# A change to a kernel

A Trainium2 kernel in Tile for eight cores. Each change is traced through the code before it is run; then its result is given, and at the end why.

## The reference

~~~python
import numpy as np
import jax
import jax.numpy as jnp
def _softmax(x, axis=-1):
    return jax.nn.softmax(x, axis=axis)
def _gelu(x):
    return jax.nn.gelu(x, approximate=True)
def _silu(x):
    return jax.nn.silu(x)
def _sigmoid(x):
    return jax.nn.sigmoid(x)
def _layernorm(x, axis=-1, eps=1e-05):
    m = jnp.mean(x, axis=axis, keepdims=True)
    v = jnp.var(x, axis=axis, keepdims=True)
    return (x - m) / jnp.sqrt(v + eps)
def _scatter_add(tgt, idx, src, axis=0):
    return tgt.at[idx].add(src)
def _segment_sum(src, seg, n):
    return jax.ops.segment_sum(src, seg, n)
kernel_name = 'mk_adaln_d1_jaxref_r4_66d669'
def setup_float32(seed: int=0):
    np.random.seed(seed)
    _w = jnp.asarray
    def _L0_attn_setup():
        import jax, jax.numpy as jnp
        import numpy as np
        H = 16
        E = 256
        D = E // H
        M = 256
        EPS = 1e-12
        key = jax.random.key(0)
        ks = jax.random.split(key, 12)
        s = 0.02
        B, S = (8, 256)
        return {'hidden_states': jax.random.normal(ks[0], (B, S, E), jnp.float32), 'Wq': jax.random.normal(ks[1], (E, E), jnp.float32) * s, 'bq': jnp.zeros((E,), jnp.float32), 'Wk': jax.random.normal(ks[2], (E, E), jnp.float32) * s, 'bk': jnp.zeros((E,), jnp.float32), 'Wv': jax.random.normal(ks[3], (E, E), jnp.float32) * s, 'bv': jnp.zeros((E,), jnp.float32), 'dist_emb': jax.random.normal(ks[4], (2 * M - 1, D), jnp.float32) * s, 'Wo': jax.random.normal(ks[5], (E, E), jnp.float32) * s, 'bo': jnp.zeros((E,), jnp.float32), 'ln_gamma': jnp.ones((E,), jnp.float32), 'ln_beta': jnp.zeros((E,), jnp.float32)}
    _L0_attn_in = _L0_attn_setup()
    def _L0_ffn_setup():
        import jax, jax.numpy as jnp
        import numpy as np
        B, T, D_IN, D_OUT = (4, 512, 256, 256)
        N_EXPERTS, N_ACTIVE = (8, 2)
        key = jax.random.key(0)
        k1, k2, k3, k4, k5 = jax.random.split(key, 5)
        s_in = 1.0 / np.sqrt(D_IN)
        x = jax.random.normal(k1, (B, T, D_IN), dtype=jnp.float32)
        w_router = jax.random.uniform(k2, (N_EXPERTS, D_IN), jnp.float32, -s_in, s_in)
        b_router = jax.random.uniform(k3, (N_EXPERTS,), jnp.float32, -s_in, s_in)
        w_experts = jax.random.uniform(k4, (N_EXPERTS, D_OUT, D_IN), jnp.float32, -s_in, s_in)
        b_experts = jax.random.uniform(k5, (N_EXPERTS, D_OUT), jnp.float32, -s_in, s_in)
        return {'x': x, 'w_router': w_router, 'b_router': b_router, 'w_experts': w_experts, 'b_experts': b_experts}
    _L0_ffn_in = _L0_ffn_setup()
    _L0_c = _w((lambda *s: np.random.randn(*s).astype(np.float32) * 0.05)(16, 256))
    _L0_wmod = _w((lambda *s: np.random.randn(*s).astype(np.float32) * 0.05)(256, 6 * 256) * 256 ** (-0.5))
    _d = {'L0_attn_hidden_states': _L0_attn_in['hidden_states'], 'L0_attn_Wq': _L0_attn_in['Wq'], 'L0_attn_bq': _L0_attn_in['bq'], 'L0_attn_Wk': _L0_attn_in['Wk'], 'L0_attn_bk': _L0_attn_in['bk'], 'L0_attn_Wv': _L0_attn_in['Wv'], 'L0_attn_bv': _L0_attn_in['bv'], 'L0_attn_dist_emb': _L0_attn_in['dist_emb'], 'L0_attn_Wo': _L0_attn_in['Wo'], 'L0_attn_bo': _L0_attn_in['bo'], 'L0_attn_ln_gamma': _L0_attn_in['ln_gamma'], 'L0_attn_ln_beta': _L0_attn_in['ln_beta'], 'L0_ffn_w_router': _L0_ffn_in['w_router'], 'L0_ffn_b_router': _L0_ffn_in['b_router'], 'L0_ffn_w_experts': _L0_ffn_in['w_experts'], 'L0_ffn_b_experts': _L0_ffn_in['b_experts'], 'L0_c': _L0_c, 'L0_wmod': _L0_wmod}
    _x0 = _d['L0_attn_hidden_states']
    _d['L0_attn_hidden_states'] = jax.random.normal(jax.random.fold_in(jax.random.key(0), 1), (16, 512, 256), dtype=_x0.dtype)
    del _x0
    return _d
def reference_float32(L0_attn_hidden_states, L0_attn_Wq, L0_attn_bq, L0_attn_Wk, L0_attn_bk, L0_attn_Wv, L0_attn_bv, L0_attn_dist_emb, L0_attn_Wo, L0_attn_bo, L0_attn_ln_gamma, L0_attn_ln_beta, L0_ffn_w_router, L0_ffn_b_router, L0_ffn_w_experts, L0_ffn_b_experts, L0_c, L0_wmod):
    def _L0_attn_ref(hidden_states, Wq, bq, Wk, bk, Wv, bv, dist_emb, Wo, bo, ln_gamma, ln_beta):
        import jax, jax.numpy as jnp
        import numpy as np
        H = 16
        E = 256
        D = E // H
        M = 256
        EPS = 1e-12
        B, S, _ = hidden_states.shape
        def heads(x):
            return x.reshape(B, S, H, D).transpose(0, 2, 1, 3)
        q = heads(hidden_states @ Wq + bq)
        k = heads(hidden_states @ Wk + bk)
        v = heads(hidden_states @ Wv + bv)
        scores = jnp.einsum('bhqd,bhkd->bhqk', q, k)
        pos_l = jnp.arange(S)[:, None]
        pos_r = jnp.arange(S)[None, :]
        dist_idx = pos_l - pos_r + M - 1
        pos_emb = dist_emb[dist_idx]
        rel_q = jnp.einsum('bhld,lrd->bhlr', q, pos_emb)
        rel_k = jnp.einsum('bhrd,lrd->bhlr', k, pos_emb)
        scores = (scores + rel_q + rel_k) / jnp.sqrt(jnp.asarray(D, scores.dtype))
        probs = jax.nn.softmax(scores, axis=-1)
        ctx = jnp.einsum('bhqk,bhkd->bhqd', probs, v)
        ctx = ctx.transpose(0, 2, 1, 3).reshape(B, S, E)
        h = ctx @ Wo + bo + hidden_states
        mu = jnp.mean(h, axis=-1, keepdims=True)
        var = jnp.mean(jnp.square(h - mu), axis=-1, keepdims=True)
        out = (h - mu) * jax.lax.rsqrt(var + EPS) * ln_gamma + ln_beta
        return out
    def _L0_ffn_ref(x, w_router, b_router, w_experts, b_experts):
        import jax, jax.numpy as jnp
        import numpy as np
        B, T, D_IN, D_OUT = (4, 512, 256, 256)
        N_EXPERTS, N_ACTIVE = (8, 2)
        gamma = jax.nn.softmax(jnp.einsum('btd,ed->bte', x, w_router) + b_router, axis=-1)
        _, expert_ids = jax.lax.top_k(gamma, N_ACTIVE)
        mask = (expert_ids[..., None] == jnp.arange(N_EXPERTS)).any(axis=-2)
        y_all = jnp.einsum('btd,eod->bteo', x, w_experts) + b_experts
        y = jnp.einsum('bte,bteo->bto', mask.astype(x.dtype), y_all)
        return y
    x = L0_attn_hidden_states
    mod = (_silu(L0_c) @ L0_wmod).reshape(L0_c.shape[0], 6, 1, -1)
    sa, ca, ga, sb, cb, gb = (mod[:, 0], mod[:, 1], mod[:, 2], mod[:, 3], mod[:, 4], mod[:, 5])
    ga = (2 * (ga >= 0) - 1) * jnp.maximum(jnp.abs(ga), 0.25)
    gb = (2 * (gb >= 0) - 1) * jnp.maximum(jnp.abs(gb), 0.25)
    h = _layernorm(x, axis=-1) * (1 + ca) + sa
    x = x + ga * _L0_attn_ref(h, L0_attn_Wq, L0_attn_bq, L0_attn_Wk, L0_attn_bk, L0_attn_Wv, L0_attn_bv, L0_attn_dist_emb, L0_attn_Wo, L0_attn_bo, L0_attn_ln_gamma, L0_attn_ln_beta)
    h = _layernorm(x, axis=-1) * (1 + cb) + sb
    x = x + gb * _L0_ffn_ref(h, L0_ffn_w_router, L0_ffn_b_router, L0_ffn_w_experts, L0_ffn_b_experts)
    return x
_drawn_inputs = setup_float32
def setup_float32(seed=0):
    import zlib
    import numpy as np
    out = dict(_drawn_inputs(seed))
    spreads = {'L0_attn_bq': (0.0, 0.8),
     'L0_attn_bk': (0.0, 2.0),
     'L0_attn_bv': (0.0, 0.38),
     'L0_attn_bo': (0.0, 0.308),
     'L0_attn_ln_gamma': (1.0, 0.2),
     'L0_attn_ln_beta': (0.0, 0.1)}
    factors = {'L0_attn_Wq': 8.0,
     'L0_attn_Wk': 8.0,
     'L0_attn_Wv': 7.136,
     'L0_attn_dist_emb': 8.0,
     'L0_attn_Wo': 3.45,
     'L0_ffn_b_experts': 4.674}
    for name, (base, spread) in spreads.items():
        noise = np.random.default_rng([zlib.crc32(name.encode()), seed]).standard_normal(out[name].shape)
        drawn = base * np.exp(spread * noise) if base else spread * noise
        out[name] = jnp.asarray(drawn.astype(out[name].dtype))
    for name, factor in factors.items():
        out[name] = (out[name] * factor).astype(out[name].dtype)
    return out
def setup_inputs():
    return {k: jnp.asarray(v).astype(jnp.bfloat16) for k, v in setup_float32(0).items()}
def reference(**inputs):
    out = reference_float32(**{k: v.astype(jnp.float32) for k, v in inputs.items()})
    return jax.tree.map(lambda v: v.astype(jnp.bfloat16), out)
~~~

## The kernel

This version passes the check below. Parts that the changes do not touch are left out, as marked.

~~~python
from contextlib import ExitStack
import concourse.bass as bass
from concourse import mybir
from concourse.kernels.custom_comms.mesh import tile_mesh_allgather_device
BF = mybir.dt.bfloat16
F32 = mybir.dt.float32
ALU = mybir.AluOpType
ACTF = mybir.ActivationFunctionType
AX = mybir.AxisListType
ET = mybir.EngineType
EXP_SHIFT = -20.0
ZLO, ZHI = 1e-30, 1e30
def input_shard_spec():
    c = ("core_a", "core_b", "hbm")
    return {"L0_attn_hidden_states": (c, None, None), "L0_c": (c, None)}
def ap_of(base, offset, dims):
    return bass.AP(tensor=base.tensor, offset=base.offset + offset, ap=[list(base.ap[0])] + dims)
class Kern:
    def __init__(self, tc, ins, es):
        self.tc, self.nc, self.ins, self.es = tc, tc.nc, ins, es
        self.big = es.enter_context(tc.sbuf_pool(name="big", bufs=1))
        self.cst = es.enter_context(tc.sbuf_pool(name="cst", bufs=1))
        self.dr = es.enter_context(tc.tile_pool(name="dr", bufs=1, space=bass.MemoryType.DRAM))
        self.ps, self.nS = None, 3
    def open_ps(self, name, nS):
        if self.ps is not None:
            self.psc.__exit__(None, None, None)
        self.psc = self.tc.psum_pool(name=name, bufs=1, reuse_waits="tile") if name else None
        self.ps = self.psc.__enter__() if name else None
        self.nS = nS
    def S(self, shape=None, dt=F32):
        return self.ps.tile(shape or [128, 2, 512], dt, tag="S", bufs=self.nS, name="S")
    def B(self, shape=None, dt=F32):
        return self.ps.tile(shape or [128, 512], dt, tag="B", bufs=6, name="B")
    def W(self, shape=None, dt=F32):
        return self.ps.tile(shape or [128, 512], dt, tag="W", bufs=1, name="W")
    def copy(self, eng, out, in_):
        nc = self.nc
        if eng == "a":
            nc.scalar.activation(out=out, in_=in_, func=ACTF.Copy)
        elif eng == "v":
            nc.vector.tensor_copy(out=out, in_=in_)
        else:
            nc.gpsimd.tensor_copy(out=out, in_=in_)
    def bias_copy(self, eng, out, in_, bias):
        nc = self.nc
        if eng == "a":
            nc.scalar.activation(out=out, in_=in_, func=ACTF.Identity, bias=bias, scale=1.0)
        else:
            nc.vector.tensor_scalar(out=out, in0=in_, scalar1=bias, scalar2=None, op0=ALU.add)
    def setup(self):
# ... lines 52 to 55 left out
        ident = cst.tile([128, 128], BF, name="ident")
# ... lines 57 to 60 left out
        idf = cst.tile([128, 128], F32, name="idf")
        nc.gpsimd.tensor_copy(out=idf[:], in_=ident[:])
        self.idf = idf
        x = early.tile([128, 8, 256], BF, name="x")
# ... lines 65 to 67 left out
        c4 = early.tile([4, 128], BF, name="c4")
        nc.scalar.dma_start(out=c4[:], in_=g("c").rearrange("b (k p) -> (b k) p", p=128))
        wmod = early.tile([128, 2, 1536], BF, name="wmod")
# ... lines 71 to 75 left out
        for n, q in (("Wk", nc.scalar), ("Wq", nc.sync), ("Wv", nc.sync)):
            wr[n] = early.tile([128, 2, 256], BF, name="w" + n)
        wload = lambda n, q: q.dma_start(out=wr[n][:], in_=g("attn_" + n).rearrange("(k p) f -> p k f", p=128))
        wload("Wk", nc.sync)
        E_sb = early.tile([128, 4, 16], BF, name="E_sb")
        nc.vector.memset(E_sb[:], 0.0)
        brow = early.tile([32, 4, 32], BF, name="brow")
# ... lines 83 to 91 left out
        rows = cst.tile([128, 3, 256], BF, name="rows")
# ... lines 93 to 98 left out
        gam = cst.tile([128, 2, 256], BF, name="gam")
        nc.sync.dma_start(out=gam[:, 0, :], in_=g("attn_ln_gamma").partition_broadcast(128))
        nc.sync.dma_start(out=gam[:, 1, :], in_=g("attn_ln_beta").partition_broadcast(128))
        self.Wo = cst.tile([128, 2, 256], BF, name="Wo")
        nc.sync.dma_start(out=self.Wo[:], in_=g("attn_Wo").rearrange("(k p) f -> p k f", p=128))
        self.bexp = cst.tile([128, 256], BF, name="bexp")
        nc.vector.memset(self.bexp[:], 0.0)
        nc.sync.dma_start(out=self.bexp[0:8, :], in_=g("ffn_b_experts"))
        wro = early.tile([8, 256], BF, name="wro")
        nc.sync.dma_start(out=wro[:], in_=g("ffn_w_router"))
        ones = cst.tile([128, 128], BF, name="ones")
# ... lines 110 to 112 left out
        self.zer = cst.tile([128, 272], BF, name="zer")
        nc.vector.memset(self.zer[:], 0.0)
        st = early.tile([128, 8, 6], F32, name="st")
        mv = early.tile([128, 8, 2], F32, name="mv")
        rs = early.tile([128, 8], F32, name="rs")
        nb = early.tile([128, 8], F32, name="nb")
        xn = early.tile([128, 8, 256], F32, name="xn")
        def ln_a(b):
            o = slice(4 * b, 4 * b + 4)
            for t in range(4 * b, 4 * b + 4):
                nc.vector.bn_stats(out=st[:, t, :], in_=x[:, t, :])
            for t in range(4 * b, 4 * b + 4):
                nc.vector.bn_aggr(out=mv[:, t, :], in_=st[:, t, :])
            self.rstd(rs[:, o], mv[:, o, 1], 1e-5)
        def ln_b(b):
            o = slice(4 * b, 4 * b + 4)
            nc.vector.scalar_tensor_tensor(out=nb[:, o], in0=mv[:, o, 0], scalar=-1.0, in1=rs[:, o], op0=ALU.mult, op1=ALU.mult)
            for t in range(4 * b, 4 * b + 4):
                if t % 2:
                    nc.scalar.activation(out=xn[:, t, :], in_=x[:, t, :], func=ACTF.Identity, scale=rs[:, t : t + 1], bias=nb[:, t : t + 1])
                else:
                    nc.vector.tensor_scalar(out=xn[:, t, :], in0=x[:, t, :], scalar1=mv[:, t, 0:1], scalar2=rs[:, t : t + 1],
                                            op0=ALU.subtract, op1=ALU.mult)
# ... lines 136 to 138 left out
        e1 = early.tile([128, 2, 2], F32, name="e1")
# ... lines 140 to 142 left out
        sT = early.tile([128, 2, 2], BF, name="sT")
        nc.vector.tensor_tensor(out=sT[:], in0=cpv, in1=e1[:], op=ALU.mult)
        modT = cst.tile([128, 12, 2], F32, name="modT")
        self.modT = modT
        def mod(lo, hi, one):
            mp = self.ps.tile([128, 12, 2], F32, tag="C", bufs=1, name="mp")
            for et in range(lo, hi):
                for k in range(2):
                    mm(mp[:, et, :], lhsT=wmod[:, k, et * 128 : (et + 1) * 128], rhs=sT[:, k, :], start=(k == 0), stop=(k == 1))
            nc.vector.tensor_copy(out=modT[:, lo:hi], in_=mp[:, lo:hi])
            nc.vector.tensor_scalar(out=modT[:, one : one + 2, :], in0=modT[:, one : one + 2, :], scalar1=1.0, scalar2=None, op0=ALU.add)
# ... lines 154 to 158 left out
        for n, eng in (("Wk", nc.vector), ("Wq", nc.gpsimd)):
            wp[n] = early.tile([128, 2, 16, 2, 16], BF, name="p" + n)
            for k in range(2):
                eng.tensor_copy(out=wp[n][:, k], in_=wr[n][:, k].rearrange("p (h d) -> p h d", h=16).unsqueeze(2).to_broadcast([128, 16, 2, 16]))
        e4 = early.tile([128, 4, 4, 2, 16], BF, name="e4")
# ... lines 164 to 166 left out
        biasT = early.tile([128, 13], F32, name="biasT")
# ... lines 168 to 170 left out
        Tf = cst.tile([128, 1024], BF, name="Tf")
        T = cst.tile([128, 1024], BF, name="T")
        hm = early.tile([128, 1], F32, name="hmask")
        nc.vector.tensor_scalar(out=hm[:], in0=biasT[:, 8:9], scalar1=-1.0, scalar2=1.0, op0=ALU.mult, op1=ALU.add)
        self.Tf, self.T = Tf, T
        hT = cst.tile([128, 2, 1024], BF, name="hT")
        self.hT = hT
        self.qP = cst.tile([128, 4, 2, 512], BF, name="qP")
        self.kP = cst.tile([128, 4, 2, 512], BF, name="kP")
        def do_hT(b):
            for k in range(2):
                tp = self.B()
                for j in range(4):
                    nc.tensor.transpose(tp[:, j * 128 : (j + 1) * 128], xn[:, 4 * b + j, k * 128 : (k + 1) * 128], idf[:])
                o = hT[:, k, 512 * b : 512 * b + 512]
                if k == 0:
                    nc.vector.tensor_scalar(out=o, in0=tp[:], scalar1=modT[:, 2 + k, b : b + 1],
                                            scalar2=modT[:, k, b : b + 1], op0=ALU.mult, op1=ALU.add)
                else:
                    nc.scalar.activation(out=o, in_=tp[:], func=ACTF.Identity, scale=modT[:, 2 + k, b : b + 1],
                                         bias=modT[:, k, b : b + 1])
        def proj(n, b, h2):
            for hq in (2 * h2, 2 * h2 + 1):
# ... lines 194 to 197 left out
                if n == "Wk":
                    hi = early.tile([128, 512], BF, tag="hi", bufs=3, name="hi")
# ... lines 200 to 221 left out
        Qd = self.early1.tile([128, 32, 4, 32], BF, name="Qd")
        self.Qd = Qd
        n = 0
        for r in range(4):
            for gg in range(4):
                o = Qd[32 * r : 32 * r + 32].rearrange("p (q g b) j m -> p g q (b j) m", q=4, g=4)[:, gg]
                i = self.qP[32 * gg : 32 * gg + 32].rearrange("p q b (j r m) -> p r q (b j) m", j=4, r=4)[:, r]
                self.copy("vpvvavpvvapvavpv"[n], o, i)
                n += 1
        proj("Wk", 1, 0)
        proj("Wk", 1, 1)
        self.V = cst.tile([128, 8, 16, 17], BF, name="V")
# ... lines 234 to 242 left out
        sel = cst.tile([128, 8, 128], BF, name="sel")
# ... lines 244 to 248 left out
        wrT = cst.tile([128, 2, 8], F32, name="wrT")
# ... lines 250 to 254 left out
        sB = early.tile([128, 2, 2, 128], BF, name="sB")
        nc.gpsimd.tensor_copy(out=sB[:], in_=sT[:].unsqueeze(3).to_broadcast([128, 2, 2, 128]))
        self.GG = cst.tile([128, 2, 3, 256], BF, name="GG")
        sg = cst.tile([128, 2, 256], BF, name="sg")
# ... lines 259 to 264 left out
        def rest():
            P = nc.gpsimd
            for b in range(2):
                G = self.GG[:, b, 0:3:2, :]
# ... lines 269 to 298 left out
    def k_unit(self, u, eng):
# ... lines 300 to 302 left out
        N = 383 if i == 0 else 511
        w0 = 384 - 128 * i + y0
        ks = self.wk.tile([128, 2, 640], BF, tag="ks" + eng, bufs=3, name="ks")
        s = self.S()
        for gg in range(2):
            r = 2 * gp + gg
            nc.tensor.matmul(s[:, gg, 0:N], lhsT=self.kP[32 * r : 32 * r + 32, hq, b, 128 * i : 128 * i + 128],
                             rhs=self.Tf[32 * r : 32 * r + 32, w0 : w0 + N], start=True, stop=True)
        self.copy(eng, ks[:, :, y0 : y0 + N], s[:, :, 0:N])
        if (b, hq) not in self.kds:
            self.kds[b, hq] = self.dr.tile([128, 4, 4, 640], BF, tag="kd%d_%d" % (b, hq), name="kd")
        return u, ks
    def k_half(self, u, gg, ks):
        b, hq, i, gp = u
        y0 = 0 if i < 2 else 128
        N = 383 if i == 0 else 511
        w0 = 384 - 128 * i + y0
        r = 2 * gp + gg
        s = self.W()
        self.nc.tensor.matmul(s[:, 0:N], lhsT=self.kP[32 * r : 32 * r + 32, hq, b, 128 * i : 128 * i + 128],
                              rhs=self.Tf[32 * r : 32 * r + 32, w0 : w0 + N], start=True, stop=True)
        self.copy("v", ks[:, gg, y0 : y0 + N], s[:, 0:N])
    def k_fill(self, u, ks):
        i = u[2]
        if i == 0:
            self.copy("p", ks[:, :, 383:639], ks[:, :, 382:383].to_broadcast([128, 2, 256]))
        elif i == 1:
            self.copy("p", ks[:, :, 511:639], ks[:, :, 510:511].to_broadcast([128, 2, 128]))
        else:
            self.copy("p", ks[:, :, 0:128], ks[:, :, 511:639])
    def k_write(self, u, ks):
        b, hq, i, gp = u
        self.nc.sync.dma_start(out=self.kds[b, hq][:, 2 * gp : 2 * gp + 2, i, 0:639], in_=ks[:, :, 0:639])
    def acc(self, b, hq, i):
        src = self.kds[b, hq][:]
        skew = bass.AP(tensor=src.tensor, offset=src.offset + 640 * i + 127, ap=[[10239, 128], [2560, 4], [1, 512]])
        self.nc.gpsimd.dma_start(out=self.relq[b][:, 4 * hq : 4 * hq + 4, i, :], in_=skew, accum_op=ALU.add)
    def s_qk(self, us):
        ss = []
        for b, hq, i, gp in us:
            for gg in range(2):
                r = 2 * gp + gg
                s = self.ps.tile([128, 512], F32, tag="S1", bufs=6, name="S")
                self.nc.tensor.matmul(s[:], lhsT=self.kP[32 * r : 32 * r + 32, hq, b, 128 * i : 128 * i + 128],
                                      rhs=self.qP[32 * r : 32 * r + 32, hq, b, :], start=True, stop=False)
                ss.append(s)
        return ss[0:2], ss[2:4]
    def s_unit(self, u, s):
        nc = self.nc
        b, hq, i, gp = u
        pr = self.wk3.tile([128, 2, 512], BF, tag="pr", bufs=4, name="pr") if self.pr0 is None else self.pr0
        self.pr0 = None
        for gg in range(2):
            nc.tensor.matmul(s[gg][:], lhsT=self.ident[:], rhs=self.relq[b][:, 4 * hq + 2 * gp + gg, i, :], start=False, stop=True)
        for gg in range(2):
            nc.scalar.activation(out=pr[:, gg, :], in_=s[gg][:], func=ACTF.Exp, scale=0.25, bias=EXP_SHIFT)
        return pr
    def pv(self, u, pr, C):
        nc = self.nc
        b, hq, i, gp = u
        h0 = 4 * hq + 2 * gp
        for gg in range(2):
            for lt in range(4):
                nc.tensor.matmul(C[:, lt, 2 * gp + gg, :], lhsT=pr[:, gg, 128 * lt : 128 * lt + 128],
                                 rhs=self.V[:, 4 * b + i, h0 + gg, :], start=False,
                                 stop=(i == 3 and gp == 1 and gg == 1 and lt == 3))
    def new_C(self):
        C = self.ps.tile([128, 4, 4, 17], F32, tag="C", bufs=1, name="C")
        self.nc.tensor.matmul(C[:].rearrange("p a b c -> p (a b c)"), lhsT=self.zer[:, 0:128], rhs=self.zer[:], start=True, stop=False)
        return C
    def fin(self, b, hq, C):
        nc = self.nc
        z = self.Z[:, b, hq]
        nc.vector.tensor_copy(out=z, in_=C[:, :, :, 16])
        rec = self.rec
        nc.vector.reciprocal(out=rec[:], in_=z)
        o = self.ctxn[:, b, :, hq * 64 : hq * 64 + 64].rearrange("p l (g d) -> p l g d", g=4)
        nc.vector.tensor_tensor(out=o, in0=C[:, :, :, 0:16], in1=rec[:].unsqueeze(3).to_broadcast([128, 4, 4, 16]), op=ALU.mult)
    def rstd(self, out, var, eps):
        nc = self.nc
        nc.vector.tensor_scalar(out=out, in0=var, scalar1=eps, scalar2=None, op0=ALU.add)
        nc.scalar.activation(out=out, in_=out, func=ACTF.Ln)
        nc.scalar.activation(out=out, in_=out, func=ACTF.Exp, scale=-0.5)
    def wt_load(self, e2):
        self.nc.sync.dma_start(out=self.we[:], in_=self.ins["L0_ffn_w_experts"][e2 : e2 + 4].rearrange("e (o p) d -> p e o d", p=128))
    def wt_steps(self, e0, bank, engs):
        for e2 in range(0, 4, 2):
            for k in range(2):
                w = bank([128, 2, 2, 128], BF)
                for e in range(2):
                    for o in range(2):
                        self.nc.tensor.transpose(w[:, e, o, :], self.we[:, e2 + e, o, 128 * k : 128 * k + 128], self.ident[:])
                self.copy(engs[k], self.WT[:, k, e0 + e2 : e0 + e2 + 2, :], w[:].rearrange("p e o c -> p e (o c)"))
                yield
    def tail_pre(self, b, late):
        nc = self.nc
        xr = late.tile([128, 4, 256], BF, tag="xr", bufs=1, name="xr")
        nc.sync.dma_start(out=xr[:], in_=self.ins["L0_attn_hidden_states"][b].rearrange("(t p) e -> p t e", p=128))
        mT = late.tile([128, 512], BF, name="mT%d" % b)
        nc.gpsimd.memset(mT[:], 0.0)
        yield 0, 2
        xg = late.tile([128, 4, 256], F32, name="xg%d" % b)
# ... lines 405 to 409 left out
    def tail(self, b, h, last, late, res):
        nc = self.nc
        V, A, G = nc.vector, nc.scalar, nc.gpsimd
        mm = nc.tensor.matmul
        P = (lambda shape, dt=F32: self.ps.tile(shape, dt, tag="B%d" % h, bufs=2, name="B")) if last else self.W
        xg, mT = self.pre[b]
        sx = "%d" % h
        tl = lambda shape, dt, name, **kw: late.tile(shape, dt, name=name + sx, **kw)
        t0 = 2 * h
        def lock():
            while not last and self.wbusy:
                yield None
            self.wbusy = True
        tok = slice(256 * h, 256 * h + 256)
        cT = tl([128, 2, 2, 128], BF, "cT")
        st = tl([128, 2, 6], F32, "st2")
        mv = tl([128, 2, 2], F32, "mv2")
        rs = tl([128, 2], F32, "rs2")
        nb = tl([128, 2], F32, "nb2")
        a = tl([128, 2, 256], F32, "a1")
        x1 = tl([128, 2, 256], F32, "x1")
        yield from lock()
        cp = P([128, 2, 2, 128], BF)
        for t in range(2):
            for k in range(2):
                nc.tensor.transpose(cp[:, k, t, :], self.ctxn[:, b, t0 + t, 128 * k : 128 * k + 128], self.ident[:])
        yield 0, 1
        self.copy("a" if last else "v", cT[:], cp[:])
        self.wbusy = False
        yield 0.33, 1
        yield from lock()
        hp = P([128, 2, 256])
        for t in range(2):
            tk = slice(512 * b + 128 * (t0 + t), 512 * b + 128 * (t0 + t) + 128)
            for k in range(2):
                mm(hp[:, t, 128 * k : 128 * k + 128], lhsT=self.hT[:, k, tk], rhs=self.ident[:], start=(k == 0 and t == 0), stop=False)
            mm(hp[:, t, :], lhsT=self.ones[:], rhs=self.rows[:, 1, :], start=False, stop=False)
        for t in range(2):
            for k in range(2):
                mm(hp[:, t, :], lhsT=cT[:, k, t, :], rhs=self.Wo[:, k, :], start=False, stop=(k == 1 and t == 1))
        yield 0, 1
        for t in range(2):
            V.bn_stats(out=st[:, t, :], in_=hp[:, t, :])
            yield 0.33, 0
        for t in range(2):
            V.bn_aggr(out=mv[:, t, :], in_=st[:, t, :])
        self.rstd(rs[:], mv[:, :, 1], 1e-12)
        yield 0.3, 0
        for t in range(2):
            V.scalar_tensor_tensor(out=a[:, t, :], in0=hp[:, t, :], scalar=mv[:, t, 0:1], in1=self.GG[:, b, 0, :], op0=ALU.subtract, op1=ALU.mult)
            if t:
                self.wbusy = False
            yield 0.4, t
        for t in range(2):
            V.scalar_tensor_tensor(out=x1[:, t, :], in0=a[:, t, :], scalar=rs[:, t : t + 1], in1=xg[:, t0 + t, :], op0=ALU.mult, op1=ALU.add)
            yield 0.4, 0
        for t in range(2):
            V.bn_stats(out=st[:, t, :], in_=x1[:, t, :])
            yield 0.33, 0
        for t in range(2):
            V.bn_aggr(out=mv[:, t, :], in_=st[:, t, :])
        self.rstd(rs[:], mv[:, :, 1], 1e-5)
        yield 0.3, 2
        V.scalar_tensor_tensor(out=nb[:], in0=mv[:, :, 0], scalar=-1.0, in1=rs[:], op0=ALU.mult, op1=ALU.mult)
        xn2 = tl([128, 2, 256], F32, "xn2")
        for t in range(2):
            if last and t:
                A.activation(out=xn2[:, t, :], in_=x1[:, t, :], func=ACTF.Identity, scale=rs[:, t : t + 1], bias=nb[:, t : t + 1])
            else:
                V.tensor_scalar(out=xn2[:, t, :], in0=x1[:, t, :], scalar1=rs[:, t : t + 1], scalar2=nb[:, t : t + 1], op0=ALU.mult, op1=ALU.add)
            yield 0.38, t
        h2F = tl([128, 2, 256], F32, "h2F")
        h2T = tl([128, 2, 256], BF, "h2T")
        yield from lock()
        tp = P([128, 2, 256])
        for k in range(2):
            for t in range(2):
                nc.tensor.transpose(tp[:, k, 128 * t : 128 * t + 128], xn2[:, t, 128 * k : 128 * k + 128], self.idf[:])
        yield 0, 1
        for k in range(2):
            s1, s2 = self.modT[:, 8 + k, b : b + 1], self.modT[:, 6 + k, b : b + 1]
            V.tensor_scalar(out=h2F[:, k, :], in0=tp[:, k, :], scalar1=s1, scalar2=s2, op0=ALU.mult, op1=ALU.add)
            if last:
                A.activation(out=h2T[:, k, :], in_=tp[:, k, :], func=ACTF.Identity, scale=s1, bias=s2)
            else:
                if k:
                    self.wbusy = False
                yield 0.45, 0
        if not last:
            V.tensor_copy(out=h2T[:], in_=h2F[:])
            yield 0.33, 0
        yield 0, 1
        yield from lock()
        lp = P([128, 2, 8])
        for t in range(2):
            for k in range(2):
                mm(lp[:, t, :], lhsT=h2F[:, k, 128 * t : 128 * t + 128], rhs=self.wrT[:, k, :], start=(k == 0 and t == 0), stop=False)
            mm(lp[:, t, :], lhsT=self.ones[:], rhs=self.rows[:, 2, 0:8], start=False, stop=(t == 1))
        yield 0, 1
        lg = tl([128, 2, 8], F32, "lg")
        self.copy("v", lg[:], lp[:])
        self.wbusy = False
        m8 = tl([128, 2, 8], F32, "m8")
        mk = tl([128, 2, 8], BF, "mk")
        for t in range(2):
            V.max(out=m8[:, t, :], in_=lg[:, t, :])
        V.tensor_tensor(out=mk[:], in0=lg[:], in1=m8[:, :, 1:2].to_broadcast([128, 2, 8]), op=ALU.is_ge)
        yield 0.5, 1
        def mask_rows():
            yield from lock()
            kp = P([8, 256], BF)
            for t in range(2):
                nc.tensor.transpose(kp[:, 128 * t : 128 * t + 128], mk[:, t, :], self.ident[:])
            yield 0, 1
            self.copy("a" if last else "v", mT[0:8, tok], kp[:])
            self.wbusy = False
        if not last:
            yield from mask_rows()
        mB = tl([128, 8, 256], BF, "mB")
        def hmask(e):
            hm = tl([128, 2, 256], BF, "hm", bufs=8)
            V.tensor_tensor(out=hm[:], in0=h2T[:], in1=mB[:, e, :].unsqueeze(1).to_broadcast([128, 2, 256]), op=ALU.mult)
            return hm
        if last:
            hms = []
            for eq in range(4):
                mb = P([128, 2, 256])
                for i in range(2):
                    for t in range(2):
                        mm(mb[:, i, 128 * t : 128 * t + 128], lhsT=mk[:, t, 2 * eq + i : 2 * eq + i + 1].to_broadcast([128, 128]), rhs=self.ident[:],
                           start=(i == 0 and t == 0), stop=(i == 1 and t == 1))
                self.copy("a", mB[:, 2 * eq : 2 * eq + 2, :], mb[:])
                for e in range(2 * eq, 2 * eq + 2):
                    hms.append(hmask(e))
            yield from mask_rows()
            res[b, h] = hms, x1
        else:
            md = self.dr.tile([8, 256], BF, name="md" + sx)
            nc.sync.dma_start(out=md[:], in_=mT[0:8, tok])
            yield 0.2, 3
            m0 = md[:]
            nc.sync.dma_start(out=mB[:], in_=bass.AP(tensor=m0.tensor, offset=m0.offset, ap=[[0, 128], [256, 8], [1, 256]]))
            yield 0, 3
            hms = []
            for e in range(8):
                hms.append(hmask(e))
                if e % 2:
                    yield 0, 2
            res[b, h] = hms, x1
    def ffn(self, b, h, ts, late, r, eng):
        nc = self.nc
        hms, x1 = r
        n = len(ts)
        y = self.ps.tile([128, n, 256], F32, tag="Y", bufs=4, name="y")
        mT = self.pre[b][1]
        for i, t in enumerate(ts):
            nc.tensor.matmul(y[:, i, :], lhsT=mT[:, 256 * h + 128 * t : 256 * h + 128 * t + 128], rhs=self.bexp[:], start=(i == 0), stop=False)
        for e in range(8):
            for i, t in enumerate(ts):
                for k in range(2):
                    nc.tensor.matmul(y[:, i, :], lhsT=hms[e][:, k, 128 * t : 128 * t + 128], rhs=self.WT[:, k, e, :], start=False,
                                     stop=(e == 7 and k == 1 and i == n - 1))
        ob = late.tile([128, 256 * n + 2], BF, name="ob%d%d%d" % (b, h, ts[0]))
        o1 = late.tile([128, 2, 256], F32, tag="o1", bufs=2, name="o1")
        nc.vector.tensor_tensor(out=o1[:, 0:n, :], in0=y[:], in1=self.GG[:, b, 2, :].unsqueeze(1).to_broadcast([128, n, 256]), op=ALU.mult)
        eng.tensor_tensor(out=ob[:, 0 : 256 * n].rearrange("p (t e) -> p t e", t=n), in0=o1[:, 0:n, :], in1=x1[:, ts[0] : ts[0] + n, :], op=ALU.add)
        return ob
    def z_check(self, late):
        nc = self.nc
        Z = self.Z[:].rearrange("p a b c d -> p (a b c d)")
        ok = late.tile([128, 2, 128], F32, name="zok")
        self.bad = late.tile([128, 2], BF, name="zbad")
        lo = late.tile([128, 1], F32, name="zlo")
        nc.vector.tensor_scalar(out=ok[:, 0, :], in0=Z, scalar1=ZLO, scalar2=None, op0=ALU.is_ge)
        nc.vector.scalar_tensor_tensor(out=ok[:, 1, :], in0=Z, scalar=ZHI, in1=ok[:, 0, :], op0=ALU.is_le, op1=ALU.mult)
        nc.vector.tensor_reduce(out=lo[:], in_=ok[:, 1, :], axis=AX.X, op=ALU.min)
        nc.vector.tensor_scalar(out=self.bad[:], in0=lo[:].to_broadcast([128, 2]), scalar1=-1.0, scalar2=1.0, op0=ALU.mult, op1=ALU.add)
    def build(self, outdst):
        tc, nc = self.tc, self.nc
        self.Z = self.cst.tile([128, 2, 4, 4, 4], F32, name="Z")
        self.WT = self.cst.tile([128, 2, 8, 256], BF, name="WT")
        self.ctxn = self.cst.tile([128, 2, 4, 256], BF, name="ctxn")
        units = [(b, hq, i, gp) for b in range(2) for hq in range(4) for i in range(4) for gp in range(2)]
        r1 = tc.sbuf_pool(name="r1", bufs=1, side="right")
        p1 = r1.__enter__()
        wep = tc.sbuf_pool(name="wep", bufs=1, side="right")
        self.we = wep.__enter__().tile([128, 4, 2, 256], BF, name="we")
        e1 = tc.sbuf_pool(name="early1", bufs=1, side="right")
        self.early1 = e1.__enter__()
        manual = tc.manual_schedule(engines={ET.PE, ET.Activation, ET.DVE, ET.SP, ET.Pool})
        manual.__enter__()
        self.open_ps("ps0", 3)
        with tc.sbuf_pool(name="early", bufs=1) as early:
            self.early = early
            rest = self.setup()
        self.wt_load(0)
        wt = self.wt_steps(0, self.S, "va")
        wk = tc.sbuf_pool(name="wk", bufs=1, side="right")
        self.wk = wk.__enter__()
        r0 = tc.sbuf_pool(name="r0", bufs=1, reuse_waits="tile")
        p0 = r0.__enter__()
        self.relq = [p0.tile([128, 16, 4, 512], BF, name="relq0"), p1.tile([128, 16, 4, 512], BF, name="relq1")]
        LR, LP = 5, 2
        NK, KP = 54, 2
        self.kds, prs = {}, {}
        kq = iter(range(64))
        pend = []
        def k_next(eng):
            n = next(kq, None)
            if n is not None:
                pend.append(self.k_unit(units[n], eng))
        def k_flush():
            while pend:
                kk = pend.pop(0)
                self.k_fill(*kk)
                self.k_write(*kk)
        self.open_ps("ps1", 4)
        nd = nk = 0
        for gp in range(2):
            for m in range(32):
                self.d_tile(m, gp, "avava"[nd % 5])
                if nd * NK // 64 != (nd + 1) * NK // 64:
                    k_next("va"[nk % 2])
                    k_flush()
                    nk += 1
                if nd in (20, 25, 30, 35):
                    next(wt, None)
                if nd == 42:
                    self.wt_load(4)
                if nd % 4 == 3:
                    next(rest, None)
                nd += 1
        seq = [(b, hq, i) for b in range(2) for hq in range(4) for i in range(4)]
        for n in range(KP):
            k_next("va"[n % 2])
        for n in range(5):
            self.acc(*seq[n])
        k_flush()
        for n in range(5, LR):
            self.acc(*seq[n])
        wk.__exit__(None, None, None)
        e1.__exit__(None, None, None)
        self.open_ps("ps2", 3)
        wk3 = tc.sbuf_pool(name="wk3", bufs=1, side="right", reuse_waits="tile")
        self.wk3 = wk3.__enter__()
        self.pr0 = self.wk3.tile([128, 2, 512], BF, tag="pr", bufs=4, name="pr")
        self.rec = self.wk3.tile([128, 4, 4], F32, name="rec")
        wk2 = tc.sbuf_pool(name="wk2", bufs=1, side="right", reuse_waits="tile")
        self.wk2 = wk2.__enter__()
        wt = self.wt_steps(4, self.W, "vv")
        state = {"bg": []}
        res, self.pre, self.wbusy = {}, {}, False
        def do_pv(n):
            b, hq, i, gp = units[n]
            if i == 0 and gp == 0:
                state["C"] = self.new_C()
            self.pv(units[n], prs.pop(n), state["C"])
            if i == 3 and gp == 1:
                self.fin(b, hq, state["C"])
                if hq == 3 and b == 0:
                    r0.__exit__(None, None, None)
                    state["lt"] = tc.sbuf_pool(name="late", bufs=1, reuse_waits="tile")
                    state["late"] = late = state["lt"].__enter__()
                    def pre():
                        yield from self.tail_pre(0, late)
                        state["bg"] += [[self.tail(0, h, False, late, res), 0] for h in range(2)]
                        yield 0, 12
                        yield from self.tail_pre(1, late)
                    state["bg"].append([pre(), 0])
        def k_bg():
            for m in kq:
                u = units[m]
                ks = self.wk2.tile([128, 2, 640], BF, tag="ks", bufs=2, name="ks")
                for gg in range(2):
                    self.k_half(u, gg, ks)
                    yield
                self.k_fill(u, ks)
                if u[:2] not in self.kds:
                    self.kds[u[:2]] = self.dr.tile([128, 4, 4, 640], BF, tag="kd%d_%d" % u[:2], name="kd")
                self.k_write(u, ks)
        kb = k_bg()
        def bg_step(n, budget):
            for g in list(state["bg"]):
                while budget > 0 and g[1] <= n:
                    r = next(g[0], self)
                    if r is self:
                        state["bg"].remove(g)
                        break
                    if r is None:
                        break
                    budget -= r[0]
                    g[1] = n + r[1]
                    if r[1]:
                        break
        ss = self.s_qk(units[0:2])
        for n, u in enumerate(units):
            if n % 2 == 0 and n // 2 + LR < 32:
                self.acc(*seq[n // 2 + LR])
            prs[n] = self.s_unit(u, ss[n % 2])
            if n >= LP:
                do_pv(n - LP)
            if n % 2 and n < 63:
                ss = self.s_qk(units[n + 1 : n + 3])
            if n in (6, 8, 10, 12):
                next(wt, None)
            elif n >= 14:
                next(kb, None)
            if n >= 32:
                bg_step(n, 0.9)
        for n in range(64 - LP, 64):
            do_pv(n)
        manual.__exit__(None, None, None)
        wk2.__exit__(None, None, None)
        wk3.__exit__(None, None, None)
        wep.__exit__(None, None, None)
        r1.__exit__(None, None, None)
        lt1 = tc.sbuf_pool(name="late1", bufs=1, side="right", reuse_waits="tile")
        late1 = lt1.__enter__()
        n = 64
        while state["bg"]:
            bg_step(n, 1)
            n += 1
        self.open_ps("ps3", 0)
        out = outdst(late1)
        next(out)
        with tc.high_priority(-4000):
            for h in range(2):
                out.send((0, h, 0, 2, self.ffn(0, h, (0, 1), late1, res[0, h], nc.gpsimd)))
            self.z_check(late1)
        for h in range(2):
            for _ in self.tail(1, h, True, late1, res):
                pass
            flags = self.emit(h, late1, out, res)
        out.close()
        redo = self.z_flag(flags, late1)
        self.open_ps(None, 0)
        state["lt"].__exit__(None, None, None)
        lt1.__exit__(None, None, None)
        with tc.If(redo):
            self.redo(outdst)
    def emit(self, h, late, out, res):
        if h == 0:
            return out.send((1, 0, 0, 2, self.ffn(1, 0, (0, 1), late, res[1, 0], self.nc.vector)))
        for t in range(2):
            ob = self.ffn(1, 1, (t,), late, res[1, 1], self.nc.vector)
            if t == 1:
                self.nc.gpsimd.tensor_copy(out=ob[:, 256:258], in_=self.bad[:])
            flags = out.send((1, 1, t, 1, ob))
        return flags
    def z_flag(self, flags, late):
        nc = self.nc
        fl = late.tile([128, 1], BF, name="fl")
        fi = late.tile([1, 1], mybir.dt.int32, name="fi")
        one = late.tile([128, 1], BF, name="one")
        nc.vector.memset(one[:], 1.0)
        nc.vector.tensor_reduce(out=fl[:], in_=flags, axis=AX.X, op=ALU.max)
        fp = self.ps.tile([1, 1], F32, tag="Y", bufs=4, name="fp")
        nc.tensor.matmul(fp[:], lhsT=fl[:], rhs=one[:], start=True, stop=True)
        nc.vector.tensor_copy(out=fi[:], in_=fp[:])
        return nc.values_load(fi[0:1, 0:1])
    def redo(self, outdst):
        tc, nc = self.tc, self.nc
        with tc.sbuf_pool(name="safe", bufs=1) as sp:
            self.open_ps("ps4", 2)
            for b in range(2):
                for hq in range(4):
                    for g in range(4):
                        self.safe_head(b, hq, g, sp)
            self.open_ps("ps5", 0)
            self.bad = sp.tile([128, 2], BF, name="nobad")
            nc.vector.memset(self.bad[:], 0.0)
            out = outdst(sp)
            next(out)
            res = {}
            for b in range(2):
                for _ in self.tail_pre(b, sp):
                    pass
                for h in range(2):
                    for _ in self.tail(b, h, True, sp, res):
                        pass
                    if b == 0:
                        out.send((0, h, 0, 2, self.ffn(0, h, (0, 1), sp, res[0, h], nc.vector)))
                    else:
                        self.emit(h, sp, out, res)
            out.close()
            self.open_ps(None, 0)
    def skewed(self, lhs, tab, w0, sp, nm):
        nc = self.nc
        ps = self.S()
        pf = ps[:].rearrange("p a b -> p (a b)")
        for c0, c1 in ((0, 512), (512, 639)):
            nc.tensor.matmul(pf[:, c0:c1], lhsT=lhs, rhs=tab[:, w0 + c0 : w0 + c1], start=True, stop=True)
        full = sp.tile([128, 640], BF, tag="full", bufs=3, name="full")
        self.copy("a", full[:, 0:639], pf[:, 0:639])
        fd = self.dr.tile([128, 640], BF, tag="fd", bufs=4, name="fd")
        nc.sync.dma_start(out=fd[:, 0:639], in_=full[:, 0:639])
        src = fd[:]
        o = sp.tile([128, 512], BF, tag=nm, bufs=8, name=nm)
        nc.sync.dma_start(out=o[:], in_=bass.AP(tensor=src.tensor, offset=src.offset + 127, ap=[[639, 128], [1, 512]]))
        return o
    def safe_head(self, b, hq, g, sp):
        nc = self.nc
        mm = nc.tensor.matmul
        rows = slice(32 * g, 32 * g + 32)
        q, k = self.qP[rows, hq, b, :], self.kP[rows, hq, b, :]
        blk = lambda x, i: x[:, 128 * i : 128 * i + 128]
        lk = [self.skewed(blk(k, i), self.Tf[rows, :], 384 - 128 * i, sp, "lks") for i in range(4)]
        lq = [self.skewed(blk(q, i), self.T[rows, :], 384 - 128 * i, sp, "lqs") for i in range(4)]
        h = 4 * hq + g
        for l in range(4):
            s = self.ps.tile([128, 512], F32, tag="X", bufs=2, name="sx")
            mm(s[:], lhsT=blk(q, l), rhs=k, start=True, stop=False)
            mm(s[:], lhsT=self.ident[:], rhs=lq[l][:], start=False, stop=False)
            for i in range(4):
                mm(blk(s, i), lhsT=blk(lk[i], l), rhs=self.ident[:], start=False, stop=(i == 3))
            m = sp.tile([128, 1], F32, tag="m", bufs=2, name="m")
            nc.vector.tensor_reduce(out=m[:], in_=s[:], axis=AX.X, op=ALU.max)
            nc.vector.tensor_scalar(out=m[:], in0=m[:], scalar1=-0.25, scalar2=None, op0=ALU.mult)
            p = sp.tile([128, 512], BF, tag="p", bufs=2, name="p")
            nc.scalar.activation(out=p[:], in_=s[:], func=ACTF.Exp, scale=0.25, bias=m[:])
            pt = self.W([128, 4, 128], BF)
            for i in range(4):
                nc.tensor.transpose(pt[:, i, :], blk(p, i), self.ident[:])
            pT = sp.tile([128, 4, 128], BF, tag="pT", bufs=2, name="pT")
            nc.vector.tensor_copy(out=pT[:], in_=pt[:])
            c = self.ps.tile([128, 17], F32, tag="C", bufs=1, name="cx")
            for i in range(4):
                mm(c[:], lhsT=pT[:, i, :], rhs=self.V[:, 4 * b + i, h, :], start=(i == 0), stop=(i == 3))
            rec = sp.tile([128, 1], F32, tag="rec", bufs=2, name="recx")
            nc.vector.reciprocal(out=rec[:], in_=c[:, 16:17])
            nc.vector.tensor_scalar(out=self.ctxn[:, b, l, 16 * h : 16 * h + 16], in0=c[:, 0:16], scalar1=rec[:], scalar2=None, op0=ALU.mult)
def kernel(tc, ins, outs):
    nc = tc.nc
    with ExitStack() as es:
        kn = Kern(tc, ins, es)
        def outdst(late):
            plan = ((0, 0, 0, 2), (0, 1, 0, 2), (1, 0, 0, 2), (1, 1, 0, 1), (1, 1, 1, 1))
            every = {k: late.tile([128, 8, 256 * k[3] + (2 if k == plan[4] else 0)], BF, name="every%d%d%d" % k[:3]) for k in plan}
            ov = outs[0][:].rearrange("(r b) (t p) e -> b p r t e", b=2, p=128)
            with tc.collective(replica_groups=[list(range(8))], shared_outs=[v[:] for v in every.values()], sems=5) as cc:
                for n in range(5):
                    b, h, t0, nt, ob = yield
                    ev = every[b, h, t0, nt]
                    cc.remote_dma_broadcast_einops(ev[:], ob[:, 0 : ev.shape[2]], remote_sem=cc.sems[n], repeat="R p f -> S p R f")
                    cc.wait_inc(cc.sems[n], 16, acquire=[ev[:]])
                    for t in range(nt):
                        for r in (0, 4):
                            nc.sync.dma_start(out=ov[b, :, r : r + 4, 2 * h + t0 + t], in_=ev[:, r : r + 4, 256 * t : 256 * t + 256])
            yield every[plan[4]][:, :, 256]
        kn.build(outdst)
def dev_kernel(tc, ins, outs):
    nc = tc.nc
    with ExitStack() as es:
        kn = Kern(tc, ins, es)
        def outdst(late):
            for n in range(5):
                b, h, t0, nt, ob = yield
                t = 2 * h + t0
                nc.sync.dma_start(out=outs[0][b, 128 * t : 128 * (t + nt)].rearrange("(t p) e -> p t e", p=128), in_=ob[:, 0 : 256 * nt].rearrange("p (t e) -> p t e", t=nt))
            yield ob[:, 256:257]
        kn.build(outdst)
~~~

## The check

Each version is built for the chip and then run in the instruction-level simulator with its race detector on. The run must end, and the outputs must be finite and agree with the reference within bounds. A version can fail by a data race, a semaphore race, a deadlock, NaN or inf, wrong values, a read of memory that it has not written, or a refusal by the build. The simulator fills memory that was never written with NaN and refuses most reads of bytes that still belong to an earlier tile. Tile gives a tile its slot at its first write; tiles of one tag take their slots in the order in which the code first writes them, while other ready work may be reordered; a deadlock over slots is found when the kernel is built.

## Change 1, to the kernel above

~~~diff
--- before.py
+++ after.py
@@ -679,7 +679,7 @@
         def k_bg():
             for m in kq:
                 u = units[m]
-                ks = self.wk2.tile([128, 2, 640], BF, tag="ks", bufs=2, name="ks")
+                ks = self.wk2.tile([128, 2, 640], BF, tag="ks", bufs=5, name="ks")
                 for gg in range(2):
                     self.k_half(u, gg, ks)
                     yield
@@ -712,7 +712,7 @@
                 ss = self.s_qk(units[n + 1 : n + 3])
             if n in (6, 8, 10, 12):
                 next(wt, None)
-            elif n >= 14:
+            elif n >= 13 and n % 2 and not self.wbusy:
                 next(kb, None)
             if n >= 32:
                 bg_step(n, 0.9)
~~~

### Trace

1. Hunk by hunk:
   - Hunk 1 raises tag `ks` in pool `wk2` from 2 to 5 slots of 2·640·2 = 2560 bytes, shape unchanged.
   - Hunk 2 changes when `next(kb, None)` runs: it was every n >= 14; it is now odd n >= 13 with `self.wbusy` false. It moves the `k_half` matmuls into PSUM tag `W`, the `k_fill` copies and the `k_write` DMAs into `kds[1, 3]`.

2. Does the larger pool fit? It grows by 7680 bytes. `wk2` plus `wk3` now hold 5·2560 + 4·2048 + 64 = 21056 bytes. In the earlier phase the same right-hand place held `early1` with `Qd` (8192) and `wk` with `ksv` and `ksa` (2·3·2560 = 15360), at least 23552 bytes, beside the same `cst`, relq0, relq1 and `we`. Once relq0 is released, the printed `late` tiles come to about 57 KiB against relq0's 64 KiB. The old phase stays the larger one, so space closes.

3. Can `k_half` collide with a tail over the single `W` slot? Each `self.wbusy = False` follows the holder's last PSUM read: the cT copy, `a` at t=1, h2F at k=1, the lg copy, the mT copy. `k_half` writes and drains `W` within one call. The test `not self.wbusy` closes this.

4. How many kb calls are needed? The d loop draws 54 units and KP draws 2, so kb has units 56 to 63, all (1, 3, i, gp). Each unit yields twice, and `self.k_write(u, ks)` runs on the call after its second yield. Unit 56 is written in call 3, 57 in call 5, 59 in call 9, 61 in call 13, 62 in call 15 and 63 in call 17.

5. When are they read? `self.acc(*seq[n // 2 + LR])` with LR = 5 reaches seq 28 to 31 at n = 46, 48, 50, 52. The skewed read has row offset 640i + 127 - p + j, over all four heads, so acc(1,3,i) needs both gp units of block i. Call 17 must therefore occur by n = 51, since acc is issued first in iteration 52. The old schedule reached call 17 at n = 30.

6. New count before the tails: n = 13, 15, ..., 33 gives 11 calls. `fin(0, 3)` runs at n = 33 through `do_pv(31)` and starts `pre()`. Its first yield `0, 2` holds it to n = 35, where kb has already made call 12. Six of the nine odd trips 35 to 51 are needed, so at most three may be refused.

7. Does `wbusy` refuse more? `tail_pre` is partly left out, so let N0 be the first trip that steps the two tails; N0 is at least 36, because `list(state["bg"])` was copied before they were appended. With budget 0.9:
   - N0: h0 locks for cp. N0+1: h0 frees, h1 locks. N0+2: h1 frees.
   - N0+3: h0 locks for hp. N0+4 spends 0.33+0.33+0.3 on it. N0+5: h0 frees after `a`, h1 locks at once.
   - N0+6 to N0+8: h1 holds hp while h0 eats the budget. N0+9: h1 frees.
   - N0+10: h0 locks for tp. N0+11: free. N0+12: free. N0+13: locked for lp. N0+14: free.

8. kb is tested before `bg_step`, so trip n sees the state after n-1. For N0 = 36, trips 37, 41, 43, 45 and 47 are refused. Call 13 comes at 39, 14 at 49, 15 at 51. Block i=2 is complete by n = 50 (unit 61, call 13). Unit 62 is written at 51, but unit 63 needs two more calls.

9. Does the hidden start matter? N0 = 37 gives 15 calls by 51 (37, 47, 49 allowed); N0 = 38 gives 15; 39 gives 16; 40 gives 15; 41 to 43 give 16. Only a start at 44 or later reaches 17. The omitted part of `tail_pre` is five lines after a start at 35, so such a delay is possible but unlikely.

10. Consequence: at n = 52 acc(1,3,3) reads `kds[1, 3][:, 2:4, 3, :]`, whose only writer, unit 63's `k_write`, is issued later. Tile can order that later write only behind the read. The tile `kd1_3` is fresh, and no other line writes those bytes. The DMA would add unwritten bytes into `self.relq[1]`, which `s_unit` for unit 63 feeds through the PE into Exp. No wait is missing, so this is not a race.

11. Weighing: space and the `W` slot close. The late producer is the fault, certain for every start up to 43. The forecast is a read of never-written DRAM at acc(1,3,3), with NaN downstream as its sign if it is reported by value.

Verdict before the run: it reads memory that it has not written, or goes out of bounds (chance of passing: 8 in 100).

### Result

The version produced NaN or inf.

~~~text
concourse.bass_interp.WorkerFailure: Worker process crashed during simulation: 1 (exit code 1), 2 (exit code 1), 3 (exit code 1), 4 (exit code 1), 5 (exit code 1), 6 (exit code 1), 7 (exit code 1), 8 (exit code 1)
Worker 1 raised bass_rust.NonfiniteError: kd_2357 has 131072 nan elements, 50%
(The other workers' errors are in this exception's `raised`, and on stderr.)
~~~

## Trying a fix

Steps 8 and 10 found it. The skewed read covers 128·4·512 = 262144 elements of `kd`; the 131072 NaNs are half, matching the two heads of unit 63 missing from `acc(1,3,3)`. A repair must supply call 17 before n = 52, keeping the `wbusy` guard.

~~~diff
--- before.py
+++ after.py
@@ -713,5 +713,5 @@
             if n in (6, 8, 10, 12):
                 next(wt, None)
-            elif n >= 13 and n % 2 and not self.wbusy:
+            elif n >= 3 and n % 2 and not self.wbusy:
                 next(kb, None)
             if n >= 32:
~~~

Odd trips 3 to 35 are 17 calls, and no tail can set `wbusy` before trip 36, so unit 63 is written at n = 35 whatever the left-out lines do. The weight transposes keep even trips 6 to 12, and each user drains `W` within its step. The five `ks` slots and odd cadence stay. The new risk is the first `ks` write at n = 3, sooner after `wk` closes; Tile waits on the old tiles there, and their users come earlier. Chance of passing: 90 in 100.

The patched version passed the check.

The pass bears out the late write of unit 63; the patched version was not run on a chip. It cures the fault: unit 63 is written at n = 35. "each user drains `W` within its step" holds for `wt_steps` and `k_half`; tails hold it across yields. "must supply call 17" is too strict: `KP = 4`, untried, leaves units 58 to 63, done on call 13. The start at trip 13 is given up for one at trip 3, and `wbusy` now refuses none of the 17 calls.

## Why change 1 failed

A write issued after a read cannot feed it; that follows from the order in which the code issues `k_write` and `acc`. Before change 1, `elif n >= 14:` called `k_bg` on every trip, so its last write came before any tail existed to hold `wbusy`.

On a chip the harm is real (not run): stale DRAM bytes would be added into `relq` and reach Exp.

The trace in hindsight. The forecast named the right fault, but its verdict named the wrong report: the run ended as NaN, not as a refused read of unwritten memory. Steps 4, 5 and 8 decided it, and the counts of step 9 hold. Step 7 is wrong in one detail: h0 does not eat the budget through N0+8. It shares N0+7 with h1 and, after its `yield 0.3, 2`, rests at N0+8, where h1 spends the budget; `wbusy` is held all the same, so the counts stand.

Step 11 is false in "NaN downstream as its sign": the message names kd_2357, the DRAM tile that is read.

Steps 7 to 9 rest on the left-out lines of `tail_pre`, which set N0. Step 7 also passes over `tail_pre(1, late)`, which wakes at N0+11 and may spend budget at N0+13; that could move h0's lp lock, but no start up to 43 would reach call 17 in time by it. The failing run leaves N0 open, but settles the doubt about a start at 44 or later: such a start would reach call 17 by n = 47 and leave no half missing. The patched version makes its calls before any tail, so its pass says nothing of N0. The space and `W` slot closings met no contradiction.

To carry over. When a background generator's call rate is cut or made conditional on a lock, count the calls each write needs, including the extra call when the write follows a yield, and compare the last one with the trip that first reads those bytes.
